# A change to a kernel

A Trainium2 kernel in raw Bass. Each change is traced through the code before it is run; then its result is given, and at the end why.

## The inputs

The reference program's inputs, by name, type and shape:

~~~text
L0_attn_x: float32 [16, 256, 128]
L0_attn_WQ_w: float32 [128, 128]
L0_attn_WQ_b: float32 [128]
L0_attn_WK_w: float32 [128, 128]
L0_attn_WK_b: float32 [128]
L0_attn_WV_w: float32 [128, 128]
L0_attn_WV_b: float32 [128]
L0_attn_Wo_w: float32 [128, 128]
L0_attn_Wo_b: float32 [128]
L0_ffn_router_w: float32 [8, 128]
L0_ffn_w_fc: float32 [8, 128, 512]
L0_ffn_b_fc: float32 [8, 512]
L0_ffn_w_proj: float32 [8, 512, 128]
L0_ffn_b_proj: float32 [8, 128]
L0_c: float32 [16, 128]
L0_wmod: float32 [128, 768]
~~~

## The kernel

This version passes the check below. Parts that the changes do not touch are left out, as marked.

~~~python
from contextlib import ExitStack
import numpy as np
import concourse.bass as bass
from concourse import mybir
F32 = mybir.dt.float32
F32R = mybir.dt.float32r
BF16 = mybir.dt.bfloat16
U32 = mybir.dt.uint32
I32 = mybir.dt.int32
ALU = mybir.AluOpType
ACT = mybir.ActivationFunctionType
AX = mybir.AxisListType.X
B, T, D = 16, 256, 128
HEADS, DK = 16, 8
P = 128
TILES = T // P
GROUPS = HEADS // 4
ROWS = 32
WAYS = ROWS // DK
UNITS = 3 * GROUPS
LAG = 7
EXPERTS, HID = 8, 512
# ... lines 23 to 30 left out
GROUP_TILES = [n * TILES for n in GROUP_B]
GROUP_FROM = [0, GROUP_TILES[0]]
# ... lines 33 to 35 left out
RING = 6
# ... lines 37 to 47 left out
class Step:
    def __init__(self, t, i=None, u=0):
        self.t, self.i, self.u = t, i, u
    def has(self, d):
        return 0 <= self.t + d < B
# ... lines 53 to 57 left out
    def wait(self, eng, sem, d, per, n):
        if self.t + d >= 0:
            eng.wait_ge(sem, self.value(d, per, n))
# ... lines 61 to 69 left out
    def pick(self, ap, axis, d):
        b = self.t + d
        if self.i is None:
            index = [slice(None)] * len(ap.shape)
            index[axis] = b
            return ap[tuple(index)]
        names = [f"x{n}" for n in range(len(ap.shape))]
        left = " ".join("(tt uu)" if n == axis else x for n, x in enumerate(names))
        right = " ".join("tt uu" if n == axis else x for n, x in enumerate(names))
        v = ap.rearrange(f"{left} -> {right}", uu=2)
        index = [slice(None)] * len(v.shape)
        index[axis] = bass.ds(self.i + b // 2, 1)
        index[axis + 1] = b % 2
        v = v[tuple(index)]
        names = [f"y{n}" for n in range(len(v.shape))]
        new = names[:axis] + [f"(y{axis} y{axis + 1})"] + names[axis + 2:]
        return v.rearrange(f"{' '.join(names)} -> {' '.join(new)}")
def steps(eng, emit):
# ... lines 88 to 90 left out
        for u in range(2):
            emit(Step(FIRST + u, i, u))
# ... lines 93 to 111 stand in the diff
assert PLACE + 2 < LONE * RING
SORT_PARTS = (0, 4, 6, 12, 16, 18, 24, 28, 30, 36, 38, 40, 40, 40, 40, 40)
assert SORT_PARTS[-1] == 2 * GROUP_TILES[0]
# ... lines 115 to 118 left out
def exp_unit(n):
    return ((n - LAG) % UNITS, -1 if n < LAG else 0)
# ... lines 121 to 133 stand in the diff
                return x, d - back
    return None
def block_program(nc, x, c_t, wmod, wqkv, bqkv, wo, bo, router, w_fc, b_fc, w_proj, b_proj,
                  cos, sin, ident, causal, route, places, blank, out):
    with ExitStack() as ctx:
        def sb(name, shape, dt=F32):
            return ctx.enter_context(nc.sbuf_tensor(name, shape, dt))
        def psum(name):
            return ctx.enter_context(nc.psum_tensor(name, [P, 512], F32))
        def sem(name):
            return ctx.enter_context(nc.semaphore(name))
        def parted(name, shapes):
            sizes = [int(np.prod(shape)) for shape in shapes]
            whole = sb(name, [P, sum(sizes)])
            parts, at = [], 0
            for shape, size in zip(shapes, sizes):
                dims = [f"x{n}" for n in range(len(shape))]
                kw = {d: v for d, v in zip(dims[1:], shape[1:])}
                parts.append(whole[:, at:at + size].rearrange(f"p ({' '.join(dims)}) -> p {' '.join(dims)}", **kw))
                at += size
            return whole, parts
        turned_a = sb("turned_a", [P, 2 * T])
# ... lines 156 to 158 left out
        wqk_s = sb("wqk_s", [P, 4, P])
# ... lines 160 to 162 left out
        ident_s = sb("ident_s", [P, P])
# ... lines 164 to 166 left out
        wqkv_s = sb("wqkv_s", [P, 384])
# ... lines 168 to 178 left out
        c_exp = sb("c_exp", [P, B])
        c_den = sb("c_den", [P, B])
# ... lines 181 to 189 stand in the diff
        x_in = [sb(f"x_in{n}", [P, TILES, D]) for n in range(2)]
        stats = sb("stats", [P, TILES, 6])
# ... lines 192 to 198 stand in the diff
        v_wide = [v_wides[:, n] for n in range(2)]
        with nc.sbuf_tensor("k_diags", [P, 2, GROUPS, 4, T], F32R) as k_diags:
# ... lines 201 to 209 left out
        maxima = sb("maxima", [P, TILES, HEADS])
        shifts = sb("shifts", [P, 2, TILES, P], F32R)
        shift_t = [sb(f"shift_t{n}", [8, T], F32R) for n in range(2)]
        probs = sb("probs", [P, 2, UNITS // GROUPS, 512])
# ... lines 214 to 218 left out
        x1 = sb("x1", [P, B, TILES, D])
# ... lines 220 to 250 left out
        def over_of(t, size):
# ... lines 252 to 257 stand in the diff
        cuts = [0]
# ... lines 259 to 266 left out
        row_in = [row_in_all[:, n] for n in range(RING)]
# ... lines 268 to 271 left out
        row_t = [x_in[0][:, n, :] for n in range(2)]
        y_bias = [x_in[1][:, 0, :], x_in[1][:, 1, :], x_res[0][:, 0, :]]
        y_pair = [t[:, n * 4 * T:(n + 1) * 4 * T].rearrange("p (b a k d) -> p b a k d", b=PAIR, a=TILES, k=2)
                  for t in (after_q, over_of(probs, 8 * T)) for n in range(2)]
# ... lines 276 to 286 stand in the diff
        names = """loaded_a loaded_b loaded_c loaded_o loaded_w gate_out gate_in zeroed ones_in
        masks_ready c_exp_done c_den_done c_sig_done silu_done mod_mm gate_mm mod_done sign_done neg_done size_done gate_done
        permuted tables_tr tables_done
        causal_done stats_done moments_done eps_done rstd_done z_done zt_done ht_done
        qk_mm rot_mm v_mm qk_turned rot_turned roped_done high_done low_done k_stacked stacked k_spread v_done
        max_mm max_done shift_high shifts_done shift_tr shift_out shift_in score_mm exp_done pv_mm heads_done
        heads_tr rsum_done attn_done attn_tr attn_t_done wo_mm wo_bias wo_gated x1_done x1_kept dve_passed pool_passed
# ... lines 294 to 296 left out
        staged_done x_turned row_t_done up_mm gelu_done down_mm y_done
        y_summed y_gated final_done written sp_passed tails_done""".split()
        S = {n: sem(n) for n in names}
# ... lines 300 to 331 left out
        def _(sp):
# ... lines 333 to 335 left out
            sp.dma_start(ident_s[:], ident).then_inc(S["loaded_b"], 16)
# ... lines 337 to 341 left out
            def emit(s):
                if s.has(3):
                    s.hold(sp, S["z_done"], 1, 2, 2, S["sp_passed"])
                    sp.dma_start(x_in[(s.t + 1) % 2][:], s.pick(x_v, 0, 3)).then_inc(x_loaded[(s.t + 1) % 2], 16)
# ... lines 346 to 349 left out
                if s.t == -1:
# ... lines 351 to 353 left out
                    sp.dma_start(gate_dram, gate_row[:]).then_inc(S["gate_out"], 16)
                if s.has(-1):
                    s.hold(sp, S["x1_done"], -3, 1, 1, S["sp_passed"])
                    sp.dma_start(x_res[(s.t - 1) % 2][:], s.pick(x_v, 0, -1)).then_inc(xres_loaded[(s.t - 1) % 2], 16)
# ... lines 358 to 376 left out
                def spread_k():
                    if s.has(1):
# ... lines 379 to 381 left out
                        for w in range(4):
                            at = slice(ROWS * w, ROWS * (w + 1))
                            sp.dma_start(k_diag[(s.t + 1) % 2][at, :, w, :].bitcast(F32), k_stack[at].bitcast(F32)).then_inc(S["k_spread"], 16)
# ... lines 385 to 419 left out
            def store(n):
                sp.wait_ge(S["final_done"], PAIR * (n + 1))
                sp.dma_start(out_v[:, PAIR * n:PAIR * (n + 1)].rearrange("p b a d -> p (b a) d"),
                             x1[:, PAIR * n:PAIR * (n + 1)].rearrange("p b a d -> p (b a) d")).then_inc(S["written"], 16)
            sp.wait_ge(S["sorted_a"], 16 * 2 * GROUP_TILES[0])
            sp.wait_ge(S["score_mm"], UNITS * B)
# ... lines 426 to 450 left out
        def _(pool):
# ... lines 452 to 479 left out
            def emit(s):
# ... lines 481 to 496 left out
                def keep_causal(g, m, d):
                    if s.has(d):
                        s.hold(pool, S["exp_done"], d, UNITS, 3 * g + 2 + m, S["pool_passed"])
# ... lines 500 to 503 left out
                        nc.gpsimd.affine_select(four, four, [[0, 4], [1, P]], ALU.is_ge, 0.0, base=0,
                                                channel_multiplier=-1).then_inc(S["causal_done"], 1)
                def rope_sum():
                    if s.has(1):
                        s.hold(pool, S["rot_turned"], 1, 2, 2, S["pool_passed"])
                        s.hold(pool, S["low_done"], 0, 1, 1, S["pool_passed"])
                        nc.gpsimd.tensor_tensor(roped[:], turned_a[:], turned_b[:], ALU.add).then_inc(S["roped_done"], 1)
                wide = [P, TILES, D]
                for n in range(UNITS):
                    if n in SELECT_AT:
# ... lines 514 to 520 stand in the diff
                            for m in range(RESIDUAL_AT - TILES_AT):
                                send(*round_of(m))
                        s.hold(pool, S["moments2_done"], -2, 2, 2, S["pool_passed"])
                        nc.gpsimd.tensor_scalar_add(var_eps2[:], moments2[:, :, 1], EPS).then_inc(S["eps2_done"], 1)
                        s.wait(pool, S["eps2_done"], -2, 1, 1)
# ... lines 526 to 532 stand in the diff
                        gate = gate_now[s.t % 2]
                        s.hold(pool, S["z2_done"], -2, 2, 2, S["pool_passed"])
                        nc.gpsimd.tensor_tensor(row_scaled[:], z2[:], gate[:, 2 * D:3 * D].rearrange("p (o d) -> p o d", o=1).broadcast_to(wide),
                                                ALU.mult).then_inc(S["row_scaled"], 1)
                        s.hold(pool, S["row_scaled"], -2, 1, 1, S["pool_passed"])
# ... lines 538 to 544 stand in the diff
                        s.wait(pool, S["z_done"], 1, 2, 2)
                        nc.gpsimd.tensor_tensor(rstd[:], var_eps[:], half_s[:], ALU.pow).then_inc(S["rstd_done"], 1)
            steps(pool, emit)
            rest = NORMALISE_AT - TILES_AT
# ... lines 549 to 566 left out
            def final(b):
                pool.wait_ge(S["y_gated"], b + 1)
                nc.gpsimd.tensor_tensor(x1[:, b], y_gated[b % 2], x1[:, b], ALU.add).then_inc(S["final_done"], 1)
# ... lines 570 to 579 left out
        def _(act_e):
            act_e.wait_ge(S["loaded_a"], 32)
            nc.scalar.activation(c_exp[:], c_s[:], ACT.Exp, scale=-1.0).then_inc(S["c_exp_done"], 1)
            def gelu(i, u):
                act_e.wait_ge(S["up_mm"], i * RING + (u + 1))
                for hc in range(HC):
                    if hc == HC - 1:
                        nc.scalar.activation(y_bias[u % 3], staged[u % 3][:, HID + HC:], ACT.Copy, scale=row_in[u][:, D:D + 1])
                    nc.scalar.activation(act[u % 2][:, hc, :], ps_sc[u % 2][:, hc * P:(hc + 1) * P], ACT.Gelu_apprx_tanh,
# ... lines 589 to 595 stand in the diff
                    turned_out(i, u + 2)
            def gap_exponential(group):
                js = slice(GROUP_FROM[group], GROUP_FROM[group] + GROUP_TILES[group])
                act_e.wait_ge(S["gap_done"], group + 1)
                nc.scalar.activation(gap_exp[:, js], gap[:, js], ACT.Exp).then_inc(S["gap_exp_done"], 1)
            def emit(s):
                def high_part():
                    s.wait(act_e, S["roped_done"], 1, 1, 1)
                    s.wait(act_e, S["stacked"], 0, STACKED, STACKED)
                    s.wait(act_e, S["k_stacked"], 0, 48, 48)
                    nc.scalar.activation(high[:].rearrange("p c t -> p (c t)"), roped[:], ACT.Copy).then_inc(S["high_done"], 1)
                def exp(u, d):
                    g, c = divmod(u, 3)
                    s.wait(act_e, S["score_mm"], d, UNITS, u + 1)
                    if c == 0 and g >= 2:
                        s.wait(act_e, S["pv_mm"], d, 4, g - 1)
                    elif c == 0:
                        s.wait(act_e, S["pv_mm"], d - 1, 4, g + 3)
                    nc.scalar.activation(probs[:, g % 2, c], ps_sc[u % 2][:], ACT.Exp, scale=SCALE).then_inc(S["exp_done"], 1)
                def heads_out(g, d):
                    s.wait(act_e, S["pv_mm"], d, 4, g + 1)
                    s.wait(act_e, S["heads_tr"], d - 1, 2, 2)
                    nc.scalar.activation(heads_t[:, g, :], ps_pv[:, 0:T], ACT.Copy).then_inc(S["heads_done"], 1)
                def shift_out(g, d):
                    s.wait(act_e, S["shift_tr"], d, 4, g + 1)
                    if g >= 2:
                        s.wait(act_e, S["shift_in"], d, 4 * SHIFTED, SHIFTED * (g - 1))
                    else:
                        s.wait(act_e, S["shift_in"], d - 1, 4 * SHIFTED, SHIFTED * (g + 3))
                    nc.scalar.activation(shift_t[g % 2][:], misc[BANK[f"sh{g}"]][0:8, 0:T], ACT.Copy).then_inc(S["shift_out"], 1)
                    s.wait(act_e, S["shift_out"], d, 4, g + 1)
                    act_e.dma_start(shift_rows_of(q_stack[(s.t + d) % 2])[:, g, :], shift_t[g % 2][:].bitcast(F32)).then_inc(S["shift_in"], 16)
                def take_out(name, d):
                    bank = misc[BANK[name]]
                    if name[:2] == "sh":
                        shift_out(int(name[2]), d)
                    elif name == "attnT":
                        s.wait(act_e, S["attn_tr"], -2, 1, 1)
# ... lines 634 to 645 stand in the diff
                        s.wait(act_e, S["router_mm"], -3, 1, 1)
                        m = s.pick(mod[:], 1, -2)
                        nc.scalar.activation(h2_now[:], bank[:, 0:T], ACT.Identity,
                                             bias=m[:, 2:3], scale=m[:, 3:4]).then_inc(S["h2_done"], 1)
                for n in range(UNITS):
                    if s.t == B + 1 and n >= TILES_AT:
                        if n == TILES_AT:
                            act_e.wait_ge(S["z_done"], 2 * B)
                            for u in range(2):
                                turned_out(0, u)
                        gelu_and_turned(*round_of(n - TILES_AT))
                    u, d = exp_unit(n)
                    if s.has(d):
# ... lines 659 to 668 stand in the diff
            steps(act_e, emit)
            for n in range(TILES_IN, LONE * RING):
# ... lines 671 to 673 left out
            with act_e.Fori(LONE, ROUNDS - 1) as i:
# ... lines 675 to 679 left out
        def _(dve):
            dve.wait_ge(S["loaded_b"], 96)
            nc.vector.tensor_copy(mask_b[:], causal_s[:, 0, :]).then_inc(S["masks_ready"], 1)
            nc.vector.tensor_copy(ident_b[:], ident_s[:]).then_inc(S["masks_ready"], 1)
# ... lines 684 to 688 left out
            def permute_halves(dst, src):
                to = dst.rearrange("p (w f i g) -> p f w i g", w=4, f=2, i=DK // 2)
                of = src.rearrange("p (g w f i) -> p f w i g", g=GROUPS, w=4, f=2)
                for f in range(2):
                    nc.vector.tensor_copy(to[:, f], of[:, 1 - f]).then_inc(S["permuted"], 1)
            bias_p = turned_a[:].rearrange("p (n c) -> p n c", n=4)
            table_p = turned_b[:].rearrange("p (n c) -> p n c", n=4)
            for n in range(2):
                for dst, src in ((wqk_s, wqkv_s), (bias_p, bqkv_s)):
# ... lines 698 to 706 left out
            nc.vector.tensor_tensor(c_silu[:], c_s[:], c_sig[:], ALU.mult).then_inc(S["silu_done"], 1)
            dve.wait_ge(S["mod_mm"], 1)
            for n in range(4):
                nc.vector.tensor_scalar_add(mod[:, :, n], ps_max[0][:, n * B:(n + 1) * B],
# ... lines 711 to 725 stand in the diff
            nc.vector.tensor_copy(rope_t[:].rearrange("p n t -> p (n t)"), ps_sc[1][:]).then_inc(S["tables_done"], 1)
            def statistics(s, d, src, st, mo, sd, md):
# ... lines 728 to 732 left out
            def normalise(s, d, src, mo, rs, zz, rd, zd, readers):
# ... lines 734 to 737 left out
                for a in range(TILES):
                    nc.vector.tensor_scalar(zz[:, a, :], src[:, a, :], mo[:, a, 0:1], rs[:, a:a + 1],
                                            ALU.subtract, ALU.mult).then_inc(S[zd], 1)
# ... lines 741 to 746 left out
            def weighted(i, u):
                dve.wait_ge(S["down_mm"], i * RING + (u + 1))
                nc.vector.scalar_tensor_tensor(out=y_out[u], in0=ps_y[u % 2][:, 0:D], scalar=row_in[u][:, D:D + 1],
                                               in1=y_bias[u % 3], op0=ALU.mult, op1=ALU.add).then_inc(S["y_done"], 1)
            def final(b):
# ... lines 752 to 762 left out
                nc.vector.tensor_tensor(y_gated[b % 2], y_sum[b % 2], gate, ALU.mult).then_inc(S["y_gated"], 1)
# ... lines 764 to 769 left out
            def first_tile():
                dve.wait_ge(S["score_mm"], UNITS * B)
# ... lines 772 to 782 left out
            def choose(group):
# ... lines 784 to 793 left out
                to = slice(js.start + group, js.stop + group)
                nc.vector.tensor_tensor(chosen[:, to], hot[:, 0, js], hot[:, 1, js], ALU.add).then_inc(S["chosen_done"], 1)
            def read_ranks(group, bank):
                dve.wait_ge(S["rank_mm"], group + 1)
                n = (GROUP_TILES[group] + 1) * EXPERTS
                to = slice(GROUP_FROM[group] + group, GROUP_FROM[group] + group + GROUP_TILES[group] + 1)
                nc.vector.tensor_copy(ranks[:, to].rearrange("p n e -> p (n e)"), bank[:, RANKS_AT:RANKS_AT + n]
                                      ).then_inc(S["ranks_read"], 1)
            def first_tiles(group):
# ... lines 803 to 818 left out
                nc.vector.tensor_tensor(share[:, 1, js], first, gap_exp[:, js],
                                        ALU.mult).then_inc(S["shared"], 1)
                dve.wait_ge(S["route_step"], done + 3)
                sq = [P, EXPERTS, EXPERTS]
                nc.vector.tensor_tensor(ahead[:], before_r.rearrange("p (e f) -> p e f", f=EXPERTS),
                                        tiles_of[:].rearrange("p (o f) -> p o f", o=1).broadcast_to(sq),
                                        ALU.mult).then_inc(S["route_step"], 1)
# ... lines 826 to 830 left out
            def place(group):
# ... lines 832 to 840 left out
                for k in range(2):
                    nc.vector.tensor_tensor(slot_hot[:, k, js], slot_all[:, js], hot[:, k, js], ALU.mult).then_inc(S["route_step"], 1)
# ... lines 843 to 847 left out
            def experts_of_tiles(group):
# ... lines 849 to 851 left out
                nc.vector.tensor_tensor(reached[:, 0:ROW_TILES[group]], tile_r[:, ts].rearrange("p (n o) -> p n o", o=1).broadcast_to(wide),
                                        base[0:1].rearrange("p (o e) -> p o e", o=1).broadcast_to(wide),
                                        ALU.is_ge).then_inc(S["route_step"], 1)
# ... lines 855 to 858 left out
            def emit(s):
                def turn_with(name, dst, at, sem_name):
                    bank = misc[BANK[name]]
                    s.wait(dve, S[f"{name}_mm"], 1, 1, 1)
                    s.wait(dve, S["roped_done"], 0, 1, 1)
                    if s.t == -1:
                        dve.wait_ge(S["tables_done"], 2)
                    for n in range(2):
                        nc.vector.scalar_tensor_tensor(
                            out=dst[:, n * T:(n + 1) * T], in0=bank[:, n * T:(n + 1) * T], scalar=bias_t[:, at + n:at + n + 1],
                            in1=rope_t[:, at // 2, :], op0=ALU.add, op1=ALU.mult).then_inc(S[sem_name], 1)
# ... lines 870 to 882 left out
                def divide(a):
# ... lines 884 to 888 left out
                    nc.vector.tensor_tensor(attn[:, a], m[:, :, 0:DK],
                                            rsum[:, a, :].rearrange("p (h o) -> p h o", o=1).broadcast_to([P, HEADS, DK]),
                                            ALU.mult).then_inc(S["attn_done"], 1)
                def residual():
# ... lines 893 to 897 left out
                    nc.vector.tensor_tensor(proj_b[:], misc[BANK["wo"]][:, 0:T].rearrange("p (a d) -> p a d", a=TILES),
# ... lines 899 to 901 left out
                    nc.vector.tensor_tensor(proj_g[:], proj_b[:], gate, ALU.mult).then_inc(S["wo_gated"], 1)
# ... lines 903 to 907 left out
                def maxima_of(m):
# ... lines 909 to 918 stand in the diff
                    if g >= 2:
# ... lines 920 to 924 left out
                    m = maxima[:, :, 4 * g:4 * g + 4]
                    v = shifts[:, g % 2, :, 0:8].rearrange("p a (w f) -> p a w f", f=2)
                    nc.vector.tensor_scalar(v[:, :, :, 0], m, -1.0, None, ALU.mult).then_inc(S["shift_high"], 1)
                    s.wait(dve, S["shift_high"], 0, 4, g + 1)
                    nc.vector.scalar_tensor_tensor(out=v[:, :, :, 1], in0=m, scalar=-1.0, in1=v[:, :, :, 0].bitcast(F32),
                                                   op0=ALU.mult, op1=ALU.subtract).then_inc(S["shifts_done"], 1)
                for n in range(UNITS):
                    if s.t == B + 1 and n >= TILES_AT:
                        if n == TILES_AT:
                            first_tile()
                        tile(*round_of(n - TILES_AT))
                    if s.has(0):
# ... lines 937 to 954 stand in the diff
                        if n == 0:
# ... lines 956 to 960 left out
                    if n == LOGITS_AT and s.has(-2):
                        s.wait(dve, S["router_mm"], -2, 1, 1)
                        if s.t == LAST:
                            read_ranks(0, misc[BANK["router"]])
                            first_tiles(0)
                            place(0)
                            experts_of_tiles(0)
# ... lines 968 to 976 stand in the diff
                        divide(1)
# ... lines 978 to 981 left out
            for n in range(TILES_IN, LONE * RING):
# ... lines 983 to 987 left out
                elif n == RANK:
                    read_ranks(1, misc[BANK["router"]])
# ... lines 990 to 1007 left out
        def _(pe):
            def take(name, s):
# ... lines 1010 to 1014 left out
                return misc[BANK[name]]
            def rank(group, bank):
                pe.wait_ge(S["chosen_done"], group + 1)
                nt = GROUP_TILES[group]
                at = GROUP_FROM[group] + group
                nc.tensor.matmul(bank[:, RANKS_AT:RANKS_AT + (nt + 1) * EXPERTS], strict[:],
                                 chosen[:, at:at + nt + 1].rearrange("p n e -> p (n e)"),
                                 start=True, stop=False, skip_group_check=True)
                for n in range(nt):
                    later = nt - n
                    last = nc.tensor.matmul(
                        bank[:, RANKS_AT + (n + 1) * EXPERTS:RANKS_AT + (nt + 1) * EXPERTS].rearrange("p (n e) -> p n e", e=EXPERTS),
                        ones[:], chosen[:, at + n:at + n + 1, :].broadcast_to([P, later, EXPERTS]),
                        start=False, stop=(n == nt - 1), skip_group_check=True)
                last.then_inc(S["rank_mm"], 1)
# ... lines 1030 to 1036 stand in the diff
                for hc in range(HC):
                    last = nc.tensor.matmul(ps_sc[u % 2][:, hc * P:(hc + 1) * P], staged[u % 3][:, hc * P:(hc + 1) * P],
                                            row_t[u % 2], start=True, stop=True)
                last.then_inc(S["up_mm"], 1)
            def down(i, u):
                pe.wait_ge(S["gelu_done"], i * (RING * HC) + (u + 1) * HC)
                for hc in range(HC):
                    last = nc.tensor.matmul(ps_y[u % 2][:, 0:D], act[u % 2][:, hc, :],
                                            staged_proj[u % 3][:, hc, :],
                                            start=(hc == 0), stop=(hc == HC - 1))
                last.then_inc(S["down_mm"], 1)
# ... lines 1048 to 1056 left out
            def first_tile():
                pe.wait_ge(S["loaded_c"], 64)
                pe.wait_ge(S["max_done"], B * UNITS)
# ... lines 1060 to 1065 stand in the diff
            pe.wait_ge(S["silu_done"], 1)
            for n, j in enumerate((0, 1, 3, 4)):
                last = nc.tensor.matmul(ps_max[0][:, n * B:(n + 1) * B], wmod_s[:, j * D:(j + 1) * D], c_silu[:],
                                        start=True, stop=True)
            last.then_inc(S["mod_mm"], 1)
            for n, j in enumerate((2, 5, 4, 3)):
                last = nc.tensor.matmul(ps_max[1][0:B, n * D:(n + 1) * D], c_silu[:], wmod_s[:, j * D:(j + 1) * D],
                                        start=True, stop=True)
            last.then_inc(S["gate_mm"], 1)
            pe.wait_ge(S["masks_ready"], 4)
            pe.wait_ge(S["permuted"], 16)
            for bank, table in ((ps_sc[0], turned_a), (ps_sc[1], turned_b)):
                for n in range(4):
                    last = nc.tensor.transpose(bank[:, n * P:(n + 1) * P], table[:, n * P:(n + 1) * P], ident_s[:])
                last.then_inc(S["tables_tr"], 1)
# ... lines 1081 to 1090 stand in the diff
                        pe.wait_ge(S["gate_done"], 3)
                        pe.wait_ge(S["zeroed"], 10)
                    if m == 0:
# ... lines 1094 to 1100 stand in the diff
                        nc.tensor.matmul(bank[:].rearrange("p (w k) -> p w k", w=4), ident_b[:],
                                         mask_b[:].rearrange("p (o k) -> p o k", o=1).broadcast_to([P, 4, P]),
                                         start=False, stop=True, skip_group_check=True).then_inc(S["max_mm"], 1)
                    else:
                        w = 2 * (c - 1)
                        nc.tensor.matmul(bank[:], q[:, g, P:T], ks[:, g, w:w + 2, :].rearrange("p w k -> p (w k)"),
                                         start=True, stop=False, skip_group_check=True)
                        nc.tensor.matmul(bank[:].rearrange("p (w k) -> p w k", w=2)[:, :, P:T], ident_b[:],
                                         mask_b[:].rearrange("p (o k) -> p o k", o=1).broadcast_to([P, 2, P]),
                                         start=False, stop=True, skip_group_check=True).then_inc(S["max_mm"], 1)
                def scores(u, d):
# ... lines 1112 to 1114 left out
                    if u >= 2:
                        s.wait(pe, S["exp_done"], d, UNITS, u - 1)
                    else:
                        s.wait(pe, S["exp_done"], d - 1, UNITS, UNITS + u - 1)
# ... lines 1119 to 1122 left out
                    if c < 2:
                        for n in range(2):
                            last = nc.tensor.matmul(bank[:, n * T:(n + 1) * T], ks[:, g, 2 * c + n, 0:P], q[:, g, :],
                                                    start=True, stop=True)
                    else:
                        for w in range(4):
                            last = nc.tensor.matmul(bank[:, w * P:(w + 1) * P], ks[:, g, w, P:T], q[:, g, P:T],
                                                    start=True, stop=True)
                    last.then_inc(S["score_mm"], 1)
                def shift_turned(g, d):
                    s.wait(pe, S["shifts_done"], d, 4, g + 1)
                    bank = take(f"sh{g}", s)
                    for a in range(TILES):
                        last = nc.tensor.transpose(bank[:, a * P:(a + 1) * P], shifts[:, g % 2, a, :].bitcast(F32), ident_s[:])
                    last.then_inc(S["shift_tr"], 1)
                def weigh(g, d):
# ... lines 1139 to 1148 left out
                    for a in range(TILES):
                        for w in range(4):
                            last = nc.tensor.matmul(
# ... lines 1152 to 1154 left out
                    last.then_inc(S["pv_mm"], 1)
                def fill(name, d):
                    if name[:2] == "sh":
                        shift_turned(int(name[2]), d)
                    elif name[:5] == "heads":
# ... lines 1160 to 1162 left out
                        for g in range(GROUPS):
                            last = nc.tensor.transpose(bank[:, g * P:(g + 1) * P],
                                                       heads_t[:, g, a * P:(a + 1) * P], ident_s[:])
                        last.then_inc(S["heads_tr"], 1)
                    elif name == "attnT":
                        s.wait(pe, S["attn_done"], -2, 2, 2)
                        bank = take(name, s)
                        for a in range(TILES):
                            last = nc.tensor.transpose(bank[:, a * P:(a + 1) * P],
# ... lines 1172 to 1178 stand in the diff
                        last.then_inc(S["zt_done"], 1)
                    elif name == "wo":
                        s.wait(pe, S["attn_t_done"], -2, 1, 1)
# ... lines 1182 to 1184 left out
                        for a in range(TILES):
                            last = nc.tensor.matmul(bank[:, a * D:(a + 1) * D], attn_t[:, a * P:(a + 1) * P], wo_s[:],
                                                    start=True, stop=True)
                        last.then_inc(S["wo_mm"], 1)
                    elif name in ("qk", "rot"):
                        s.wait(pe, S["ht_done"], 1, 1, 1)
# ... lines 1191 to 1202 stand in the diff
                        s.wait(pe, S["z2_done"], -2, 2, 2)
                        bank = take(name, s)
                        for a in range(TILES):
                            last = nc.tensor.transpose(bank[:, a * P:(a + 1) * P], z2[:, a, :], ident_s[:])
                        last.then_inc(S["z2_tr"], 1)
                    elif name == "router":
                        s.wait(pe, S["h2_done"], -2, 1, 1)
                        bank = take(name, s)
                        for a in range(TILES):
                            last = nc.tensor.matmul(bank[:, a * EXPERTS:(a + 1) * EXPERTS], h2_now[:, a * P:(a + 1) * P],
                                                    router_s[:], start=True, stop=True)
                        last.then_inc(S["router_mm"], 1)
                        if s.t == LAST:
                            rank(0, bank)
                for n in range(UNITS):
                    if s.t == B + 1 and n >= TILES_AT:
                        if n == TILES_AT:
                            first_tile()
                        tile(*round_of(n - TILES_AT))
# ... lines 1222 to 1234 stand in the diff
                if n == RANK:
                    rank(1, misc[BANK["router"]])
# ... lines 1237 to 1253 left out
    after = np.triu(np.full((P, P), MASKED, np.float32), 1)
# ... lines 1255 to 1286 left out
~~~

## The check

Each version is built for the chip and then run in the instruction-level simulator with its race detector on. The run must end, and the outputs must be finite and agree with the reference within bounds. A version can fail by a data race, a semaphore race, a deadlock, NaN or inf, wrong values, a read of memory that it has not written, or a refusal by the build. The simulator fills memory that was never written with NaN and refuses most reads of bytes that still belong to an earlier tile. The race detector takes semaphore waits and drains, with what follows from them, as order. Queue order serves between TensorE's matmuls and transposes, except in the row-tile case below; on another engine it does not order a compute instruction's write after an earlier compute instruction's read, whatever the distance. It also counts as data races, when nothing orders them, two engines on one PSUM bank and 32-partition quadrant, reads included; two matmuls from different row tiles of one tiling mode into one bank and quadrant; and two Pool instructions in which different Q7 cores both read or both write the same 16 partitions, the cores being counted from each operand's start partition. A wait on an engine's compute instruction covers its earlier compute instructions. Most reads of SBUF or PSUM bytes last written under another tensor's name are refused, padding included.

## Change 1, to the kernel above

~~~diff
--- before.py
+++ after.py
@@ -93,19 +93,21 @@
     for t in range(LAST, B + 2):
         emit(Step(t))
 USES = {
-    0: [('zT', 1), ('attnT', -2)],
-    1: [('sh3', -1), ('qk', 1)],
-    2: [('rot', 1)],
-    3: [('wo', -2)],
-    4: [('sh0', 0)],
-    7: [('sh1', 0), ('z2T', -2)],
-    9: [('router', -2), ('v', 1)],
-    10: [('sh2', 0), ('heads0', -1), ('heads1', -1)],
+    0: [('sh3', -1), ('qk', 1)],
+    1: [('rot', 1), ('attnT', -2)],
+    3: [('sh0', 0), ('wo', -2)],
+    5: [('zT', 2)],
+    6: [('sh1', 0)],
+    7: [('z2T', -2)],
+    9: [('sh2', 0), ('router', -2), ('v', 1)],
+    10: [('heads0', -1)],
+    11: [('heads1', -1)],
 }
 MISC = [use for slot in sorted(USES) for use in USES[slot]]
-assert len(MISC) % 2 == 0
-RESIDUAL_AT, NORMALISE_AT, LOGITS_AT = 4, 6, 9
-TILES_AT = 1
+BANK = {'sh3': 0, 'qk': 1, 'rot': 2, 'attnT': 0, 'sh0': 0, 'wo': 1, 'zT': 2, 'sh1': 0, 'z2T': 1,
+        'sh2': 1, 'router': 2, 'v': 0, 'heads0': 1, 'heads1': 2}
+RESIDUAL_AT, NORMALISE_AT, LOGITS_AT = 4, 6, 10
+TILES_AT = 3
 TILES_IN = UNITS - TILES_AT
 LONE = 4
 SEARCH, MARK, RANK, PLACE = (TILES_IN + n for n in range(4))
@@ -121,13 +123,11 @@
 STACKED = 16 * 4
 SPREAD = 16 * 4
 SHIFTED = 16
-BANK = {name: n % 2 for n, (name, _) in enumerate(MISC)}
 def before(name, s):
     at = [n for n, (x, _) in enumerate(MISC) if x == name][0]
-    bank = at % 2
     for back in range(0, 3):
         for n in range(len(MISC) - 1, -1, -1):
-            if n % 2 != bank or (back == 0 and n >= at):
+            if BANK[MISC[n][0]] != BANK[name] or (back == 0 and n >= at):
                 continue
             x, d = MISC[n]
             if 0 <= s.t - back + d < B:
@@ -181,9 +181,6 @@
         c_sig = sb("c_sig", [P, B])
         c_silu = sb("c_silu", [P, B])
         mod = sb("mod", [P, B, 4])
-        gate_sign = sb("gate_sign", [B, 2 * D])
-        gate_neg = sb("gate_neg", [B, 2 * D])
-        gate_size = sb("gate_size", [B, 2 * D])
         gate_row = sb("gate_row", [B, 4 * D])
         gate_now = [sb(f"gate_now{n}", [P, 4 * D]) for n in range(2)]
         gates = sb("gates", [P, B, D])
@@ -192,7 +189,7 @@
         moments = sb("moments", [P, TILES, 2])
         var_eps = sb("var_eps", [P, TILES])
         rstd = sb("rstd", [P, TILES])
-        h_t = sb("h_t", [P, T])
+        h_t = [sb(f"h_t{n}", [P, T]) for n in range(2)]
         high = sb("high", [P, 2, T], F32R)
         low = sb("low", [P, 2, T], F32R)
         v_wides = sb("v_wides", [P, 2, TILES, HEADS, ROWS])
@@ -252,6 +249,7 @@
             flat = t[:].rearrange("p " + " ".join(f"x{n}" for n in range(len(t.shape) - 1)) + " -> p ("
                                   + " ".join(f"x{n}" for n in range(len(t.shape) - 1)) + ")")
             return flat[:, 0:size]
+        gate_sign, gate_neg, gate_size = [over_of(x1, 6 * D)[0:B, n * 2 * D:(n + 1) * 2 * D] for n in range(3)]
         wmod_s = over_of(heads_t, 6 * D)
         cos_s, sin_s = [over_of(probs, 1024)[:, n * 512:(n + 1) * 512].rearrange("p (a c) -> p a c", a=TILES) for n in range(2)]
         free = after_k
@@ -276,11 +274,12 @@
         sums = next_free(4 * T).rearrange("p (n a d) -> p n a d", n=4, a=TILES)
         y_sum = [sums[:, n] for n in range(2)]
         y_gated = [sums[:, 2 + n] for n in range(2)]
-        misc = [psum(f"misc{n}") for n in range(2)]
-        ps_max = [psum(f"ps_max{n}") for n in range(3)]
+        misc = [psum(f"misc{n}") for n in range(3)]
+        ps_max = [psum(f"ps_max{n}") for n in range(2)]
         ps_sc = [psum(f"ps_sc{n}") for n in range(2)]
         ps_pv = psum("ps_pv")
         ps_y = [ps_pv, ps_max[1]]
+        ps_turn = [ps_max[0], misc[0]]
         gate_dram = nc.dram_tensor("gate_rows", [B, 4 * D], F32).ap()
         sorted_dram = nc.dram_tensor("sorted_rows", [ALL_ROW_TILES * P, ROW], F32).ap()
         result_dram = nc.dram_tensor("results", [B * T * 2, D], F32).ap()
@@ -514,7 +513,7 @@
                         keep_causal(*SELECT_AT[n])
                     if n in (0, 5, 9):
                         sort_some((0, 5, 9).index(n))
-                    if n == 4:
+                    if n == 3:
                         rope_sum()
                     if n == RESIDUAL_AT + 1 and s.has(-2):
                         if s.t == B + 1:
@@ -526,7 +525,7 @@
                         s.wait(pool, S["z2_done"], -3, 2, 2)
                         nc.gpsimd.tensor_tensor(rstd2[:], var_eps2[:], half_s[:], ALU.pow).then_inc(S["rstd2_done"], 1)
                         nc.gpsimd.tensor_copy(s.pick(x1[:], 1, -2), x1_now[:]).then_inc(S["x1_kept"], 1)
-                    if n == NORMALISE_AT + 2 and s.has(-2):
+                    if n == NORMALISE_AT + 1 and s.has(-2):
                         if s.t == B + 1:
                             for m in range(RESIDUAL_AT - TILES_AT, NORMALISE_AT - TILES_AT):
                                 send(*round_of(m))
@@ -538,7 +537,7 @@
                         nc.gpsimd.tensor_tensor(s.pick(rows_v, 1, -2)[:, :, 0:D], row_scaled[:],
                                                 gate[:, 3 * D:4 * D].rearrange("p (o d) -> p o d", o=1).broadcast_to(wide),
                                                 ALU.add).then_inc(S["rows_done"], 1)
-                    if n == 9 and s.has(2):
+                    if n == 2 and s.has(2):
                         s.hold(pool, S["moments_done"], 2, 2, 2, S["pool_passed"])
                         nc.gpsimd.tensor_scalar_add(var_eps[:], moments[:, :, 1], EPS).then_inc(S["eps_done"], 1)
                         s.wait(pool, S["eps_done"], 2, 1, 1)
@@ -589,7 +588,7 @@
                                          bias=staged[u % 3][:, HID + hc:HID + hc + 1]).then_inc(S["gelu_done"], 1)
             def turned_out(i, u):
                 act_e.wait_ge(S["x_turned"], i * RING + (u + 1))
-                nc.scalar.activation(row_t[u % 2], ps_max[2 * (u % 2)][:, 0:P], ACT.Copy).then_inc(S["row_t_done"], 1)
+                nc.scalar.activation(row_t[u % 2], ps_turn[u % 2][:, 0:P], ACT.Copy).then_inc(S["row_t_done"], 1)
             def gelu_and_turned(i, u):
                 gelu(i, u)
                 if not (isinstance(i, int) and i * RING + u + 2 >= ALL_ROW_TILES):
@@ -634,12 +633,12 @@
                         s.wait(act_e, S["wo_mm"], -3, 1, 1)
                         nc.scalar.activation(attn_t[:], bank[:, 0:T], ACT.Copy).then_inc(S["attn_t_done"], 1)
                     elif name == "zT":
-                        s.wait(act_e, S["zt_done"], 1, 1, 1)
+                        s.wait(act_e, S["zt_done"], 2, 1, 1)
                         s.wait(act_e, S["v_mm"], 0, 1, 1)
-                        if s.t == -1:
+                        if s.t == -2:
                             act_e.wait_ge(S["mod_done"], 4)
-                        m = s.pick(mod[:], 1, 1)
-                        nc.scalar.activation(h_t[:], bank[:, 0:T], ACT.Identity,
+                        m = s.pick(mod[:], 1, 2)
+                        nc.scalar.activation(h_t[s.t % 2][:], bank[:, 0:T], ACT.Identity,
                                              bias=m[:, 0:1], scale=m[:, 1:2]).then_inc(S["ht_done"], 1)
                     elif name == "z2T":
                         s.wait(act_e, S["z2_tr"], -2, 1, 1)
@@ -659,10 +658,10 @@
                         exp(u, d)
                     if n in HEADS_OUT_AT and s.has(HEADS_OUT_AT[n][1]):
                         heads_out(*HEADS_OUT_AT[n])
-                    for name, d in USES.get(n, []):
+                    for name, d in USES.get(n - 1, []):
                         if s.has(d):
                             take_out(name, d)
-                    if n == 5 and s.has(1):
+                    if n == 4 and s.has(1):
                         high_part()
                     if s.t == LAST and n == 8:
                         gap_exponential(0)
@@ -711,15 +710,15 @@
                                             float(n % 2)).then_inc(S["mod_done"], 1)
             dve.wait_ge(S["gate_mm"], 1)
             g = ps_max[1][0:B, 0:2 * D]
-            nc.vector.tensor_scalar(gate_sign[:], g, 0.0, 2.0, ALU.is_ge, ALU.mult).then_inc(S["sign_done"], 1)
-            nc.vector.tensor_scalar(gate_neg[:], g, -1.0, 0.25, ALU.mult, ALU.max).then_inc(S["neg_done"], 1)
+            nc.vector.tensor_scalar(gate_sign, g, 0.0, 2.0, ALU.is_ge, ALU.mult).then_inc(S["sign_done"], 1)
+            nc.vector.tensor_scalar(gate_neg, g, -1.0, 0.25, ALU.mult, ALU.max).then_inc(S["neg_done"], 1)
             dve.wait_ge(S["neg_done"], 1)
-            nc.vector.tensor_tensor(gate_size[:], g, gate_neg[:], ALU.max).then_inc(S["size_done"], 1)
+            nc.vector.tensor_tensor(gate_size, g, gate_neg, ALU.max).then_inc(S["size_done"], 1)
             dve.wait_ge(S["sign_done"], 1)
             dve.wait_ge(S["size_done"], 1)
             nc.vector.tensor_scalar_add(gate_row[:, 2 * D:3 * D], ps_max[1][0:B, 2 * D:3 * D], 1.0).then_inc(S["gate_done"], 1)
             nc.vector.tensor_copy(gate_row[:, 3 * D:4 * D], ps_max[1][0:B, 3 * D:4 * D]).then_inc(S["gate_done"], 1)
-            nc.vector.scalar_tensor_tensor(out=gate_row[:, 0:2 * D], in0=gate_sign[:], scalar=-1.0, in1=gate_size[:],
+            nc.vector.scalar_tensor_tensor(out=gate_row[:, 0:2 * D], in0=gate_sign, scalar=-1.0, in1=gate_size,
                                            op0=ALU.add, op1=ALU.mult).then_inc(S["gate_done"], 1)
             dve.wait_ge(S["tables_tr"], 2)
             nc.vector.tensor_copy(bias_t[:], ps_sc[0][:].rearrange("p (n c) -> p n c", n=4)[:, :, 0]).then_inc(S["tables_done"], 1)
@@ -909,10 +908,10 @@
                     g, c = divmod(m, 3)
                     s.hold(dve, S["max_mm"], 0, UNITS, m + 1, S["dve_passed"])
                     if c == 0:
-                        to, of = maxima[:, 0, 4 * g:4 * g + 4], ps_max[m % 3][:].rearrange("p (w k) -> p w k", w=4)
+                        to, of = maxima[:, 0, 4 * g:4 * g + 4], ps_max[m % 2][:].rearrange("p (w k) -> p w k", w=4)
                     else:
                         at = 4 * g + 2 * (c - 1)
-                        to, of = maxima[:, 1, at:at + 2], ps_max[m % 3][:].rearrange("p (w k) -> p w k", w=2)
+                        to, of = maxima[:, 1, at:at + 2], ps_max[m % 2][:].rearrange("p (w k) -> p w k", w=2)
                     nc.vector.tensor_reduce(to, of, AX, ALU.max).then_inc(S["max_done"], 1)
                 def shift(g):
                     s.wait(dve, S["max_done"], 0, UNITS, 3 * g + 3)
@@ -937,18 +936,18 @@
                         maxima_of(n)
                         if n in SHIFT_AT:
                             shift(SHIFT_AT[n])
+                    if n == 1 and s.has(1):
+                        turn_with("qk", turned_a, 0, "qk_turned")
                     if n == 2 and s.has(1):
-                        turn_with("qk", turned_a, 0, "qk_turned")
-                    if n == 3 and s.has(1):
                         turn_with("rot", turned_b, 2, "rot_turned")
                     if n == RESIDUAL_AT and s.has(-2):
                         residual()
                         statistics(s, -2, x1_now, stats2, moments2, "stats2_done", "moments2_done")
-                    if n == 6 and s.has(1):
+                    if n == 5 and s.has(1):
                         low_part()
                     if n == NORMALISE_AT and s.has(-2):
                         normalise(s, -2, x1_now, moments2, rstd2, z2, "rstd2_done", "z2_done", "z2_tr")
-                    if n == 8 and s.has(2):
+                    if n == 1 and s.has(2):
                         s.slot_wait(dve, x_loaded, 2)
                         statistics(s, 2, x_in[s.t % 2], stats, moments, "stats_done", "moments_done")
                     if s.t == LAST and 4 * n < GROUP_TILES[0]:
@@ -968,9 +967,9 @@
                             dve.wait_ge(S["ranks_read"], 1)
                         nc.vector.tensor_copy(s.pick(logits[:], 1, -2),
                                               misc[BANK["router"]][:, 0:TILES * EXPERTS]).then_inc(S["logits_done"], 1)
-                    if n == 9 and s.has(1):
+                    if n == 10 and s.has(1):
                         values()
-                    if n == 10 and s.has(2):
+                    if n == 3 and s.has(2):
                         normalise(s, 2, x_in[s.t % 2], moments, rstd, z, "rstd_done", "z_done", "zt_done")
                     if n == UNITS - 1 and s.has(-1):
                         divide(0)
@@ -1030,7 +1029,7 @@
             def turn(i, u):
                 n = u // RING + 1
                 pe.wait_ge(row_loaded[u % RING], i * 16 + 16 * n)
-                nc.tensor.transpose(ps_max[2 * (u % 2)][:, 0:P], row_in[u % RING][:, 0:D], ident_s[:]).then_inc(S["x_turned"], 1)
+                nc.tensor.transpose(ps_turn[u % 2][:, 0:P], row_in[u % RING][:, 0:D], ident_s[:]).then_inc(S["x_turned"], 1)
             def up(i, u):
                 pe.wait_ge(S["row_t_done"], i * RING + (u + 1))
                 pe.wait_ge(S["staged_done"], i * RING + (u + 1))
@@ -1060,6 +1059,7 @@
                 pe.wait_ge(S["exp_done"], B * UNITS)
                 pe.wait_ge(S["heads_done"], B * 4)
                 pe.wait_ge(S["shift_out"], B * 4)
+                pe.wait_ge(S["attn_t_done"], B)
                 turn(0, 0)
                 turn(0, 1)
                 up(0, 0)
@@ -1081,10 +1081,10 @@
             def emit(s):
                 def scores_for_max(m):
                     g, c = divmod(m, 3)
-                    if m >= 3:
-                        s.wait(pe, S["max_done"], 0, UNITS, m - 2)
+                    if m >= 2:
+                        s.wait(pe, S["max_done"], 0, UNITS, m - 1)
                     else:
-                        s.wait(pe, S["max_done"], -1, UNITS, UNITS + m - 2)
+                        s.wait(pe, S["max_done"], -1, UNITS, UNITS + m - 1)
                     if s.t == 0 and m == 0:
                         pe.wait_ge(S["mod_done"], 4)
                         pe.wait_ge(S["size_done"], 1)
@@ -1094,7 +1094,7 @@
                         s.wait(pe, S["stacked"], 0, STACKED, STACKED)
                         s.wait(pe, S["k_spread"], 0, SPREAD, SPREAD)
                     q, ks = q_stack[s.t % 2], k_diag[s.t % 2]
-                    bank = ps_max[m % 3]
+                    bank = ps_max[m % 2]
                     if c == 0:
                         nc.tensor.matmul(bank[:].rearrange("p (w k) -> p w k", w=4), q[:, g, 0:P], ks[:, g, :, 0:P],
                                          start=True, stop=False, skip_group_check=True)
@@ -1172,7 +1172,7 @@
                                                        attn[:, a].rearrange("p h d -> p (h d)"), ident_s[:])
                         last.then_inc(S["attn_tr"], 1)
                     elif name == "zT":
-                        s.wait(pe, S["z_done"], 1, 2, 2)
+                        s.wait(pe, S["z_done"], 2, 2, 2)
                         bank = take(name, s)
                         for a in range(TILES):
                             last = nc.tensor.transpose(bank[:, a * P:(a + 1) * P], z[:, a, :], ident_s[:])
@@ -1191,12 +1191,12 @@
                         bank = take(name, s)
                         at = 0 if name == "qk" else 2
                         for n in range(2):
-                            last = nc.tensor.matmul(bank[:, n * T:(n + 1) * T], wqk_s[:, at + n, :], h_t[:], start=True, stop=True)
+                            last = nc.tensor.matmul(bank[:, n * T:(n + 1) * T], wqk_s[:, at + n, :], h_t[(s.t + 1) % 2][:], start=True, stop=True)
                         last.then_inc(S[f"{name}_mm"], 1)
                     elif name == "v":
                         bank = take(name, s)
                         for a in range(TILES):
-                            last = nc.tensor.matmul(bank[:, a * D:(a + 1) * D], h_t[:, a * P:(a + 1) * P], wqkv_s[:, 2 * D:3 * D],
+                            last = nc.tensor.matmul(bank[:, a * D:(a + 1) * D], h_t[(s.t + 1) % 2][:, a * P:(a + 1) * P], wqkv_s[:, 2 * D:3 * D],
                                                     start=True, stop=True)
                         last.then_inc(S["v_mm"], 1)
                     elif name == "z2T":
@@ -1222,13 +1222,13 @@
                     u, d = exp_unit(n)
                     if s.has(d):
                         scores(u, d)
+                    if s.has(0):
+                        scores_for_max(n)
                     if n in PV_AT and s.has(PV_AT[n][1]):
                         weigh(*PV_AT[n])
                     for name, d in USES.get(n, []):
                         if s.has(d):
                             fill(name, d)
-                    if s.has(0):
-                        scores_for_max(n)
             steps(pe, emit)
             for n in range(TILES_IN, LONE * RING):
                 tile(*round_of(n))
~~~

### Trace

1. Inventory, in diff order.
- `USES` is re-slotted; `BANK` becomes explicit over three banks; `LOGITS_AT` is 10 and `TILES_AT` is 3.
- `before()` compares `BANK` entries.
- `gate_sign/neg/size` become views of `x1`; `h_t` is doubled.
- `misc` has 3 banks, `ps_max` 2; `ps_turn` is `[ps_max[0], misc[0]]`.
- Pool: `rope_sum` at 3, row scaling at `NORMALISE_AT + 1`, eps/rstd at 2.
- ACT: `turned_out` reads `ps_turn`, zT moves to d=2, `USES.get(n - 1)`, `high_part` at 4.
- DVE: gate views, `ps_max[m % 2]`, qk at 1, rot at 2, low at 5, statistics at 1, normalise at 3, values at 10.
- PE: `turn` target, an `attn_t_done` wait, `max_done` thresholds, zT d=2, `h_t` index, `scores_for_max` before weigh and fill.

2. Memory. PSUM is 3+2+2+1 = 8 banks of 2 KiB. SBUF loses 3·256·4 = 3072 bytes and gains 1024, so it shrinks. The gate views are floats 0..767 of `x1`, partitions 0..15, written and read as `x1`. `gate_size` reads `gate_neg` after `neg_done`; the `gate_row` product waits on `sign_done` and `size_done`. The printed main-loop write to `x1` is `x1_kept` for block 0 at step 2, behind much later DVE signals such as `moments2_done`. Each gate instruction has at most one PSUM tensor. Closed.

3. Do two `ps_max` banks suffice? m=2 waits for m-1 = 1 maximum, unit 0, the last user of bank 0. m=11 waits for 10, unit 9 in bank 1. m=0 waits for the previous block's 11, unit 10 in bank 0; m=1 waits for 12, unit 11 in bank 1. All four thresholds are exact, and DVE reads `m % 2` too.

4. Misc chains. Bank 0: sh3, attnT, sh0, sh1, v. Bank 1: qk, wo, z2T, sh2, heads0. Bank 2: rot, zT, router, heads1. `before` scans downward in the same order, so zT finds rot, router finds zT (d=2), sh3 finds v one step back (d=0), and qk finds heads0 at d=-2. At t=17, attnT finds sh3, v, sh1 and sh0 out of range and takes attnT of the step before, which followed sh3 there; wo finds heads0 of block 15, router heads1 of block 15. The body of `take` is left out; it received the same kind of pair before.

5. Can `h_t` be overwritten too early? Step t writes block t+2 to `h_t[t % 2]`, after `v_mm` at d=0. v of block t was issued in step t-1 from `h_t[(t-1+1) % 2]`, the same buffer, after its qk and rot. Trips: t=-2 writes buffer 0, t=-1 reads 0 and writes 1, t=0 reads 1 and writes 0 after v of block 0. qk waits `ht_done` at d=1, written the step before. The `mod_done` wait moved to t=-2, the first zT. The last zT is t=13, block 15. No gap.

6. Front end. x of block t+2 is loaded by SP in step t-1 after `z_done` of block t. DVE statistics at 1, Pool rstd at 2, DVE normalise at 3 and PE zT at 5 form a forward chain. The next z waits on `zt_done` of the previous block. Pool adds eps at 2 before `rope_sum` at 3; DVE statistics does not need `rope_sum` of its own step. No cycle.

7. Rope chain: PE qk 0, rot 1; DVE 1, 2; Pool 3; ACT `high_part` 4; DVE low 5. `high_part` waits on `stacked` and `k_stacked` of block t, which SP issues in step t-1. Forward only.

8. Does a fill wait on something behind it?
- sh0 at PE 3 waits for shift(0). `SHIFT_AT` is left out, but the old order (sh0 at 4, its `scores_for_max(4)` after the fill) forces shift(0) to DVE 3 or earlier. PE 3 now issues `scores_for_max(3)` before the fill, so even DVE 3 works. The same holds for sh1 at 6 and sh2 at 9.
- attnT at PE 1 waits for sh3 to leave, at ACT 1, after `exp(6, -1)`, which waits for `pv_mm` of group 0. `PV_AT` is left out. heads0 at slot 10 needs group 3 weighed by PE 10; at a spacing of three units group 0 is weighed by slot 1, and weigh comes before fill.
- wo at PE 3 needs ACT 2, which copies slot 1. z2T at 7 needs DVE 6; ACT 8 copies it; router at 9 uses `h2_done`. sh2 at 9 waits for that same copy.
- heads0 at 10 waits for ACT 10 (sh2), whose exp needs only PE 10's score and the previous block's pv. heads1 at 11 waits for DVE 10's logits. divide runs at DVE 11.
- ACT never reaches slot 11, but it holds only heads1, which DVE reads.

9. Could `scores_for_max` ahead of weigh stall PE? m=10 needs DVE 8's maximum, hence DVE through 7: residual at 4 (wo, PE 3), low at 5 (ACT 4), normalise at 6 (Pool 5). All lie behind PE 10. m=4 needs DVE 1's qk, from PE 0. m=6 needs DVE 3, from Pool 2. Each is already issued.

10. Values at DVE 10 read bank 0 of v (PE 9). Block t+1's `v_wide` buffer was block t-1's, whose weighing ends by PE 10 with no need of DVE 10. sh3 of the next step waits for `v_done`.

11. Expert tiles at t=17 start at n=3. `ps_turn[1]` is misc[0]; its only use in this step is attnT at slot 1, read by ACT at 2, and the new `attn_t_done` wait for B=16 covers it. `ps_max[0]` and `[1]` are covered by `max_done`. Rank for group 1 goes to misc[2], another bank. wo, z2T and router use banks 1 and 2. PE z2T at 7 follows `tile(4)`, whose gelu is ACT 7, ahead of nothing it needs.

12. Sends: Pool 5 sends range(1), tile 0; Pool 7 sends tiles 1 and 2; `rest` = 3 continues. DVE 11 handles tile 8; in a ring of 6 its own slot needs tile 2 sent, which is so. The old numbers were tile 10 and sent through 4, the same margin. DVE's normalise at 6 follows tile 3, with tile 0 sent before it. SEARCH to PLACE become 9 to 12 within 24.

13. Rank at LAST writes bank 2 after the router product; DVE at 10 reads ranks before it raises `logits_done`, and heads1 at 11 waits behind that. In the old table ranks were likewise read before the logits copy.

14. Weighing. No certain fault appears. The remaining doubt is the left-out slot tables (`PV_AT`, `SHIFT_AT`) and the take body, where a deadlock would arise. The riskiest new access is the turn into misc[0] while attnT may still be read; `pe.wait_ge(S["attn_t_done"], B)` closes it. The forecast is a pass.

Verdict before the run: it passes the check (chance of passing: 82 in 100).

### Result

The version passed the check. It also gave the right result on a Trainium2 chip.

## Why change 1 passed

A near version deadlocked:

~~~text
DeadlockException: Deadlock detected!
simulate(): machine quiescent with 15 timeline(s) still parked — deadlock:
  Core 0: PE waits for ACT, ACT waits for PE.
  The program has branches, so an instruction said to be still to come may never run.
  Core 0: PE is stuck at I-7867 (EventSemaphore, just before kernel.py:1032): attn_t_done (Sem159) is 15 and mu
~~~

From that version to this one:

~~~diff
--- before.py
+++ after.py
@@ -108,5 +108,5 @@
         'sh2': 1, 'router': 2, 'v': 0, 'heads0': 1, 'heads1': 2}
 RESIDUAL_AT, NORMALISE_AT, LOGITS_AT = 4, 6, 10
-TILES_AT = 2
+TILES_AT = 3
 TILES_IN = UNITS - TILES_AT
 LONE = 4
~~~

With `ps_turn = [ps_max[0], misc[0]]`, the transposed row of an odd expert tile lands in `misc[0]`. `BANK` also puts attnT there, so PE's `first_tile` gains `pe.wait_ge(S["attn_t_done"], B)`. That wait closes the overwrite but makes PE depend on ACT's last attnT copy.

The line that keeps the dependence acyclic is `TILES_AT = 3`. In step t = B + 1 = 17, attnT of block 15 is filled at slot 1. ACT takes it out at n = 2 through `USES.get(n - 1, [])`. At n = 3 ACT enters `turned_out(0, u)` and waits on `x_turned`. PE's wait for 16 is then already satisfiable.

The near version had `TILES_AT = 2`. ACT runs its tile block before the take-out loop of the same n, so at n = 2 `turned_out(0, 0)` waited for `x_turned` before the copy. PE would raise `x_turned` only after `attn_t_done` reached 16. The message shows PE stuck with `attn_t_done (Sem159) is 15`, and PE and ACT waiting for each other. ACT's own instruction is not named; the `x_turned` wait is likely. The deciding rule is program order within each engine's queue, from the code, and the message agrees.

The trace in hindsight. The forecast was right. Step 11 decided it: it found the new use of `misc[0]`, the copy by ACT at 2 and the `attn_t_done` wait for 16. It closed the overwrite, but did not test whether that wait could deadlock: ACT must copy attnT at n = 2 before its own wait on `x_turned` at n = 3. The margin is one slot, and the near version shows it. Step 14 repeats the overwrite as the main risk and places the deadlock doubt in the left-out tables instead. Steps 4, 8 and 10 rested partly on the left-out `take` body, `SHIFT_AT`, `PV_AT` and the guessed three-unit spacing; the passing run settles those doubts for this version.

To carry over. When a reused PSUM bank gains a wait on another engine's last read, check that this read comes before that engine's own wait on the waiter, including the order of blocks within one loop trip.
